# A change to a kernel

A Trainium2 kernel in raw Bass. Each change is traced through the code before it is run; then its result is given, and at the end why.

## The inputs

From the reference program:

~~~python
kernel_name = 'mk_macaron_d2_jaxref_r8_26ffb4'
~~~

The reference program's inputs, by name, type and shape:

~~~text
L0_attn_hidden_states: float32 [16, 256, 128]
L0_attn_attention_mask: int32 [4, 512]
L0_attn_Wq: float32 [128, 128]
L0_attn_bq: float32 [128]
L0_attn_Wqa: float32 [128, 128]
L0_attn_bqa: float32 [128]
L0_attn_Wk: float32 [128, 128]
L0_attn_bk: float32 [128]
L0_attn_Wka: float32 [128, 128]
L0_attn_bka: float32 [128]
L0_attn_Wv: float32 [128, 128]
L0_attn_bv: float32 [128]
L0_attn_gamma: float32 [128]
L0_attn_beta: float32 [128]
L0_ffn_gate_w: float32 [16, 128]
L0_ffn_w_gate_up: float32 [16, 128, 128]
L0_ffn_w_down: float32 [16, 64, 128]
L0_ffn_shared_w_gate: float32 [352, 128]
L0_ffn_shared_w_up: float32 [352, 128]
L0_ffn_shared_w_down: float32 [128, 352]
L0_ffn_shared_gate_w: float32 [1, 128]
L1_attn_Wq: float32 [128, 128]
L1_attn_bq: float32 [128]
L1_attn_Wk: float32 [128, 128]
L1_attn_bk: float32 [128]
L1_ffn_Wr1: float32 [64, 128]
L1_ffn_br1: float32 [64]
L1_ffn_Wr2: float32 [8, 64]
L1_ffn_br2: float32 [8]
L1_ffn_W1: float32 [8, 512, 128]
L1_ffn_b1: float32 [8, 512]
L1_ffn_W2: float32 [8, 128, 512]
L1_ffn_b2: float32 [8, 128]
~~~

## The kernel

This version passes the check below. Parts that the changes do not touch are left out, as marked.

~~~python
import math
from contextlib import ExitStack
import concourse.bass as bass
from concourse import mybir
ALU = mybir.AluOpType
ACT = mybir.ActivationFunctionType
F32 = mybir.dt.float32
F32R = mybir.dt.float32r
AX_X = mybir.AxisListType.X
P = 128
D = 128
TILES = 4
GTOK = TILES * P
SEQ = 256
GROUPS = 8
E0, F0 = 16, 64
PAIRS = E0 // 2
SHARED = 352
SH_ROWS = [128, 128, 96]
N0 = PAIRS + len(SH_ROWS)
E1, H1 = 8, 512
CH1 = H1 // P
N1 = E1 * CH1
RING = 4
LO = 32
HI_BY_ACT = (1, 3)
EPS = 1e-5
BIG = 1.0e30
INV = float(D) ** -0.5
C_G, C_H, C_D = 0, E0 * F0, 2 * E0 * F0
C_SG = C_D + PAIRS * D
C_SU, C_SD = C_SG + SHARED, C_SG + 2 * SHARED
W0_COLS = C_SD + len(SH_ROWS) * D
W1_COLS = E1 * H1
EIGHTH = W1_COLS // GROUPS
W0_PARTS = 4
W0_PART = W0_COLS // W0_PARTS
SMALL = [
# ... lines 39 to 44 left out
FIRST_SMALL = P + E0 + 1 + TILES * E0
SMALL_AT = {}
SMALL_COLS = 0
# ... lines 48 to 50 left out
def program(nc, x_in, small_in, sel_in, w0_in, w1_in, w2_in, out):
    x_dram = x_in.rearrange("a (b p) d -> p (a b) d", p=P)
    out_dram = out.rearrange("a (b p) d -> p (a b) d", p=P)
    with ExitStack() as ctx:
        def sb(name, shape, dt=F32):
            return ctx.enter_context(nc.sbuf_tensor(name, shape, dt))
        def sem(name):
            return ctx.enter_context(nc.semaphore(name))
        X = sb("x_sb", [P, GROUPS * TILES, D])
        small = sb("small_sb", [P, SMALL_COLS])
        def split_weights(name, cols):
            high = sb(name + "_high", [P, cols], F32R)
            with nc.sbuf_tensor(name + "_raw", [P, cols], F32) as raw:
                pass
            return high, sb(name + "_low", [P, cols], F32R), raw
# ... lines 66 to 69 left out
        with nc.sbuf_tensor("attn", [P, 2, RING, GTOK], F32) as attn:
# ... lines 71 to 73 left out
        with nc.sbuf_tensor("sel_raw", [64, PAIRS + 1 + E1, P], F32) as sel_raw:
# ... lines 75 to 99 left out
        bank = [ctx.enter_context(nc.psum_tensor(f"bank{i}", [P, GTOK], F32)) for i in range(8)]
        GATE, UP = bank[0:2], bank[2:4]
        RINGB = [bank[0], bank[1], bank[2], bank[7]]
        YB = [bank[3], bank[4]]
        Y0, CB, TB, RB = bank[4], bank[5], bank[6], bank[6]
        CB2 = [bank[5], bank[7]]
        def cst(name, rows=P):
            a, w = SMALL_AT[name]
            return small[0:rows, a:a + w]
        ident = cst("ident")
        B_ROWS = SMALL_AT["bqa_row"][0]
# ... lines 111 to 121 left out
        s_ct = sem("s_comb_transposed_copied")
        s_yT, s_xo = sem("s_yT"), sem("s_x_updated_by_ffn")
        s_oT = sem("s_out_transposed")
        r0 = {n: sem("s0_" + n) for n in ("chain", "logits", "d", "exp", "comb", "combT")}
# ... lines 126 to 130 left out
        ROUTE, WIDTH = (r0, r1), (E0 + 1, E1)
        A0N = ("ln", "ln_of_1", "one", "two", "ve1", "rstd1", "ve2", "rstd2", "xn", "T", "hT", "q", "k", "qt", "v", "qT", "kT", "l1",
               "d1", "vc", "e1", "wq", "pool", "mixed", "l2", "mixt", "d2", "e2", "w2", "pk")
        a0 = {n: sem("a0_" + n) for n in A0N}
        A1N = ("ln", "ln_of_1", "one", "two", "ve1", "rstd1", "xn", "xnc", "T", "xT", "q", "k", "qT", "kT", "s", "nmax", "e", "a",
               "aT", "aTc", "o")
        a1 = {n: sem("a1_" + n) for n in A1N}
        block = ctx.enter_context(nc.Block())
        def tile_of(g, j):
            return X[:, bass.ds(g * TILES + j, 1), :]
        def group_of(g):
            return X[:, bass.ts(g, TILES), :]
        def t4(ap):
            return ap.rearrange("p (j d) -> p j d", j=TILES)
        def over(col, n):
            return col.unsqueeze(2).broadcast_to([P, TILES, n])
        def down_w(w, k):
            if k < PAIRS:
                return w[:, C_D + k * D:C_D + (k + 1) * D]
            s = k - PAIRS
            return w[0:SH_ROWS[s], C_SD + s * D:C_SD + (s + 1) * D]
        def up_w(w, k, gate):
            if k < PAIRS:
                a = (C_G if gate else C_H) + k * P
                return w[:, a:a + P]
            s = k - PAIRS
            a = (C_SG if gate else C_SU) + s * P
            return w[:, a:a + SH_ROWS[s]]
        def rows(k):
            return P if k < PAIRS else SH_ROWS[k - PAIRS]
        class Chain:
            def __init__(self, eng, s, base, n=0):
                self.eng, self.s, self.base, self.n = eng, s, base, n
            def mark(self, ins):
                self.n += 1
                ins.then_inc(self.s, 1)
            def need(self):
                self.eng.wait_ge(self.s, self.base + self.n)
        def ffn_groups(eng, f, kind, occ, back, finish, then=None, to=None):
            def after(m, r, g, p):
                return (kind, m + 1, r + 1, g + 1, 1 - p)
            back(8 * f, 8 * occ, 0, 0, after(8 * f, 8 * occ, 0, 0), None)
            with eng.Fori(0, GROUPS // 2 - 1) as i:
                for p in (1, 0):
                    g = i * 2 + (2 - p)
                    back(g + 8 * f, g + 8 * occ, g, p, after(g + 8 * f, g + 8 * occ, g, p), None)
            last = (8 * f + GROUPS - 1, 8 * occ + GROUPS - 1, GROUPS - 1)
            back(*last, (GROUPS - 1) % 2, then, to)
            finish(*last)
        def attn_groups(eng, step, finish):
            step(0, 0, False, True)
            with eng.Fori(0, GROUPS // 2 - 2) as i:
                for p in (1, 0):
                    step(i * 2 + (2 - p), p, True, True)
            step(GROUPS - 3, 1, True, True)
            step(GROUPS - 2, 0, True, True)
            step(GROUPS - 1, (GROUPS - 1) % 2, True, False)
            finish(GROUPS - 1, (GROUPS - 1) % 2)
        THEN_FFN1 = (1, 2 * GROUPS, 0, 0, 0)
        def slot0(p, k):
            q = p * N0 + k
            return q % RING if q < 16 else (q - 16) % 3
        def soon0(p, k):
            return (p * N0 + k) % (2 * N0) in (0, 1, 2, 19, 20, 21)
        @block.sync
        def _(sp):
            sp.dma_start(X[:, 0:TILES, :], x_dram[:, 0:TILES, :]).then_inc(s_x0, 16)
            sp.dma_start(small[:, 0:FIRST_SMALL], small_in[:, 0:FIRST_SMALL]).then_inc(s_small, 16)
            for n in range(W0_PARTS):
                part = slice(n * W0_PART, (n + 1) * W0_PART)
                sp.dma_start(w0raw[:, part], w0_in[:, part]).then_inc(s_raw[n], 16)
                if n == 1:
                    sp.dma_start(sel_raw[:], sel_in).then_inc(s_sel_raw, 16)
            sp.dma_start(X[:, TILES:, :], x_dram[:, TILES:, :]).then_inc(s_x1, 16)
            sp.dma_start(small[:, FIRST_SMALL:], small_in[:, FIRST_SMALL:]).then_inc(s_small2, 16)
            sp.dma_start(w1raw[:], w1_in).then_inc(s_raw1, 16)
            sp.dma_start(w2raw[:], w2_in).then_inc(s_raw2, 16)
            with sp.Fori(0, GROUPS) as g:
                sp.wait_ge(s_xo, g + 3 * GROUPS + 2)
                sp.dma_start(out_dram[:, bass.ts(g, TILES), :], group_of(g)).then_inc(s_out, 16)
            sp.wait_ge(s_out, 16 * GROUPS)
        @block.gpsimd
        def _(pool):
            nc.gpsimd.memset(mhalf[:], -0.5).then_inc(s_mhalf, 1)
            nc.gpsimd.memset(euler[:], math.e).then_inc(s_mhalf, 1)
            pool.wait_ge(s_mhalf, 2)
            def power(s_in, s_done, n, p):
                pool.wait_ge(s_in, n + 1)
                nc.gpsimd.tensor_tensor(rstd[:, p, :], ve[:, p, :], mhalf[:], ALU.pow).then_inc(s_done, 1)
            def route_exp(kind, r):
                s = ROUTE[kind]
                src, dst = ((gates[:, 0], gates[:, 1]), (rt[:, 0, 0:TILES * E1], rt[:, 1, 0:TILES * E1]))[kind]
                pool.wait_ge(s["d"], r + 1)
                nc.gpsimd.tensor_tensor(dst, euler[:, 0:src.shape[1]], src, ALU.pow).then_inc(s["exp"], 1)
            def ffn0(m, r, g, p, nxt, to):
                for k in range(N0):
                    if k == 7 and nxt:
                        route_exp(nxt[0], nxt[2])
                    if k == 0 and nxt:
                        power(s_ve, s_rstd, m + 1, 1 - p)
                    if k in (6, 10) and to == 0:
                        ve_n, rstd_n = ("ve1", "rstd1") if k == 6 else ("ve2", "rstd2")
                        power(a0[ve_n], a0[rstd_n], 0, 0)
                        power(a0[ve_n], a0[rstd_n], 1, 1)
                    M, n = rows(k), slot0(p, k)
                    pool.wait_ge(s_uh, r * N0 + k + 1)
                    nc.gpsimd.tensor_tensor(lo[0:M, n, :], work[0:M, 1, n, :], hi[0:M, n, :].bitcast(F32), ALU.subtract).then_inc(s_ul, 1)
            def add_term(r, e):
                pool.wait_ge(s1_term, r * E1 + e + 1)
                if e > 1:
                    pool.wait_ge(s1_acc, r * (E1 - 1) + e - 1)
                nc.gpsimd.tensor_tensor(yT[:], yT[:], term[:, e % 2, :], ALU.add).then_inc(s1_acc, 1)
            def ffn1(m, r, g, p, nxt, to):
                if not (isinstance(g, int) and g == 0):
                    add_term(r - 1, E1 - 1)
                for e in range(1, E1 - 1):
                    if e == 3 and nxt:
                        route_exp(1, r + 1)
                    if e == 1 and nxt:
                        power(s_ve, s_rstd, m + 1, 1 - p)
                    if e == 1 and to == 1:
                        power(a1["ve1"], a1["rstd1"], 0, 0)
                        power(a1["ve1"], a1["rstd1"], 1, 1)
                    add_term(r, e)
            def finish1(m, r, g):
                add_term(r, E1 - 1)
            def front0(m, r, g, p):
                power(s_ve, s_rstd, m, p)
                route_exp(0, r)
            none = lambda *a: None
            def step0(n, p, second, norm):
                if norm and second:
                    power(a0["ve2"], a0["rstd2"], n + 1, 1 - p)
                for k, (wl, raw, wh) in enumerate(((w1l, w1raw, w1h), (w2l, w2raw, w2h))):
                    pool.wait_ge(s_w12h, n * 2 + k + 1)
                    part = bass.ts(n, EIGHTH)
                    nc.gpsimd.tensor_tensor(wl[:, part], raw[:, part], wh[:, part].bitcast(F32),
                                            ALU.subtract).then_inc(s_w12l, 1)
                if norm:
                    if isinstance(n, int) and n == GROUPS - 2:
                        power(s_ve, s_rstd, GROUPS, 0)
                    else:
                        power(a0["ve1"], a0["rstd1"], n + 2, p)
            def step1(n, p, second, norm):
                if norm and second:
                    power(a1["ve1"], a1["rstd1"], n + 1, 1 - p)
                elif not norm:
                    power(s_ve, s_rstd, 3 * GROUPS, 0)
            front0(0, 0, 0, 0)
            ffn_groups(pool, 0, 0, 0, ffn0, none, to=0)
            attn_groups(pool, step0, lambda n, p: route_exp(0, GROUPS))
            ffn_groups(pool, 1, 0, 1, ffn0, none, then=THEN_FFN1)
            ffn_groups(pool, 2, 1, 0, ffn1, finish1, to=1)
            attn_groups(pool, step1, lambda n, p: route_exp(1, GROUPS))
            ffn_groups(pool, 3, 1, 1, ffn1, finish1)
        @block.scalar
        def _(act):
            A = nc.scalar.activation
            def w0_high(n):
                part = slice(n * W0_PART, (n + 1) * W0_PART)
                act.wait_ge(s_raw[n], 16)
                A(w0h[:, part], w0raw[:, part], ACT.Copy).then_inc(s_wh, 1)
            def take_xT(m, p):
                act.wait_ge(s_T, m + 1)
                A(xT[:, p, :], TB[:], ACT.Copy)
                A(xh[:, p, :], TB[:], ACT.Copy).then_inc(s_xh, 1)
            def take_comb(s, r, m, p):
                act.wait_ge(s["combT"], r + 1)
                A(combT[:, p, :], RB[0:64, :], ACT.Copy).then_inc(s_ct, 1)
            def hidden(r):
                act.wait_ge(r1["hid"], r + 1)
                A(hr[0:64, :], RB[0:64, :], ACT.Gelu, bias=cst("br1", 64)).then_inc(r1["gelu"], 1)
            def front0(m, r, g, p):
                w0_high(0)
                w0_high(1)
                take_xT(m, p)
                act.wait_ge(s_sel_raw, 16)
                A(sel[:], sel_raw[:], ACT.Copy).then_inc(s_sel, 1)
                w0_high(2)
                w0_high(3)
                take_comb(r0, r, m, p)
            def ahead0(n, p):
                act.wait_ge(a0["T"], n + 1)
                A(xT[:, p, :], bank[6 + p][:], ACT.Identity, bias=cst("beta"), scale=cst("gamma")).then_inc(a0["hT"], 1)
            def ahead1(n, p):
                act.wait_ge(a1["T"], n + 1)
                A(xT[:, p, :], bank[6 + p][:], ACT.Copy).then_inc(a1["xT"], 1)
            def take_y(r):
                act.wait_ge(s_dn, r * N0)
                A(yT[:], Y0[:], ACT.Copy).then_inc(s_yT, 1)
            def back0(m, r, g, p, nxt, to):
                def high(k):
                    M, n = rows(k), slot0(p, k)
                    act.wait_ge(s_u, r * N0 + k + 1)
                    if soon0(p, k) and not (isinstance(g, int) and g == 0 and k < 3):
                        act.wait_ge(s_dn, r * N0 + k - 2)
                    A(hi[0:M, n, :], work[0:M, 1, n, :], ACT.Copy).then_inc(s_uh, 1)
                kind, mn, rn, gn, pn = nxt or (None,) * 5
                for k in range(N0):
                    M = rows(k)
# ... lines 331 to 336 left out
                    if nxt and k == 4:
                        take_xT(mn, pn)
                    if kind == 1 and k == 6:
                        hidden(rn)
                    if nxt and k == 10:
                        take_comb(ROUTE[kind], rn, mn, pn)
                high(N0 - 1)
                if to == 0:
                    ahead0(0, 0)
            def finish0(m, r, g):
                take_y(r + 1)
            def back1(m, r, g, p, nxt, to):
                for kk in range(N1):
                    e, c = divmod(kk, CH1)
                    act.wait_ge(s1_up, r * N1 + kk + 1)
                    b = small[:, SMALL_AT["b1"][0] + kk:SMALL_AT["b1"][0] + kk + 1]
                    A(work[:, 0, kk % RING, :], RINGB[kk % RING][:], ACT.Gelu, bias=b).then_inc(s1_he, 1)
                    if c in HI_BY_ACT:
                        A(hi[:, kk % RING, :], RINGB[kk % RING][:], ACT.Gelu, bias=b).then_inc(s1_hiA, 1)
                    if c == 2:
                        act.wait_ge(s1_cbp, r * E1 + e + 1)
                        A(comb_bc[:, e % 2, :], CB[:], ACT.Copy).then_inc(s1_cb, 1)
                    if nxt and kk == 11:
                        take_xT(m + 1, 1 - p)
                    if to == 1 and kk == 11:
                        ahead1(0, 0)
                    if nxt and kk == 16:
                        hidden(r + 1)
                    if nxt and kk == 30:
                        take_comb(r1, r + 1, m + 1, 1 - p)
            none = lambda *a: None
            def attn0():
                def softmax_exp(n, d, e, p):
                    act.wait_ge(a0[d], n + 1)
                    for j in range(TILES):
                        cols = slice(j * D, (j + 1) * D)
                        ins = A(work[:, p, 1, cols], bank[p][:, cols], ACT.Exp, bias=mx[:, p, j:j + 1], scale=INV,
                                accum_out=rsum[:, p, j:j + 1])
                    ins.then_inc(a0[e], 1)
# ... lines 376 to 394 left out
                def finish(n, p):
                    softmax_exp(n, "d2", "e2", p)
                    take_comb(r0, GROUPS, GROUPS, 0)
# ... lines 398 to 400 left out
            def attn1():
                def transposed(n, p):
                    act.wait_ge(a1["aT"], n + 1)
                    A(attn[:, 1, 2 * p, :], bank[2 + p][:], ACT.Copy)
                    A(attn[:, 1, 2 * p + 1, :], bank[6 + p][:], ACT.Copy).then_inc(a1["aTc"], 1)
                def step(n, p, second, norm):
# ... lines 407 to 410 left out
                    if second:
                        transposed(n - 1, 1 - p)
                    else:
                        ahead1(n + 1, 1 - p)
                    act.wait_ge(a1["xn"], n + 1)
# ... lines 416 to 428 left out
                def finish(n, p):
                    transposed(n, p)
                    hidden(GROUPS)
                    take_comb(r1, GROUPS, 3 * GROUPS, 0)
# ... lines 433 to 436 left out
            act.wait_ge(s_hr1, 1)
            ffn_groups(act, 0, 0, 0, back0, finish0, to=0)
            attn0()
            ffn_groups(act, 1, 0, 1, back0, finish0, then=THEN_FFN1)
            ffn_groups(act, 2, 1, 0, back1, none, to=1)
            attn1()
            ffn_groups(act, 3, 1, 1, back1, none)
        @block.tensor
        def _(pe):
            MM = nc.tensor.matmul
            def three(dst, w_hi, w_lo, x_hi, x_lo, start, stop):
                MM(dst, w_hi, x_hi, start=start, stop=False)
                MM(dst, w_hi, x_lo, start=False, stop=False)
                return MM(dst, w_lo, x_hi, start=False, stop=stop)
            def transpose4(dst, src, n=P):
                for j in range(TILES):
                    last = nc.tensor.transpose(dst[0:n, j * P:(j + 1) * P], src(j), ident)
                return last
            def is_first(g):
                return isinstance(g, int) and g == 0
            def front_T(m, p):
                pe.wait_ge(s_xn, m + 1)
                transpose4(TB, lambda j: xn[:, p, j, :]).then_inc(s_T, 1)
            def logits0(m, r, p):
                pe.wait_ge(s_xl, m + 1)
                for j in range(TILES):
                    last = MM(RB[:, j * 32:j * 32 + E0 + 1], xT[:, p, j * P:(j + 1) * P], cst("gate0"),
                              start=True, stop=True)
                last.then_inc(r0["logits"], 1)
            def comb_T(s, r):
                pe.wait_ge(s["comb"], r + 1)
                transpose4(RB, lambda j: cm[:, j, :].bitcast(F32)).then_inc(s["combT"], 1)
            def out_T(s, count):
                pe.wait_ge(s, count)
                transpose4(TB, lambda j: yT[:, j * P:(j + 1) * P]).then_inc(s_oT, 1)
            def ahead(s, n, p):
                pe.wait_ge(s["xn"], n + 1)
                transpose4(bank[6 + p], lambda j: xn[:, p, j, :]).then_inc(s["T"], 1)
            def hidden(m, r, p):
                pe.wait_ge(s_xl, m + 1)
                MM(RB[0:64, :], cst("wr1"), xT[:, p, :], start=True, stop=True).then_inc(r1["hid"], 1)
            def logits1(r):
                pe.wait_ge(r1["gelu"], r + 1)
                for j in range(TILES):
                    last = MM(RB[:, j * 32:j * 32 + E1], hr[0:65, j * P:(j + 1) * P], cst("wr2", 65),
                              start=True, stop=True)
                last.then_inc(r1["logits"], 1)
            def up0(m, r, p, k):
                if k >= N0:
                    return up0(m + 1, r + 1, 1 - p, k - N0)
                M = rows(k)
# ... lines 488 to 497 left out
            def spread0(m, r, p, k):
                if k >= N0:
                    return spread0(m + 1, r + 1, 1 - p, k - N0)
                if k > PAIRS:
                    return
                if k == 0:
                    pe.wait_ge(s_ct, m + 1)
                if k >= 2:
                    pe.wait_ge(s_u, r * N0 + k - 1)
                elif not is_first(r):
                    pe.wait_ge(s_u, (r - 1) * N0 + PAIRS if k == 0 else r * N0)
                MM(CB2[(p + k) % 2][:], sel[:, k, :], combT[:, p, :], start=True, stop=True).then_inc(s_cb, 1)
            def down0(r, p, k):
                M, n = rows(k), slot0(p, k)
                if k == 0 and not is_first(r):
                    pe.wait_ge(s_yT, r)
                pe.wait_ge(s_ul, r * N0 + k + 1)
                three(Y0[:], down_w(w0h, k), down_w(w0l, k), hi[0:M, n, :], lo[0:M, n, :],
                      k == 0, k == N0 - 1).then_inc(s_dn, 1)
            def front0(m, r, g, p):
                front_T(m, p)
                logits0(m, r, p)
                pe.wait_ge(s_wl, 2)
                up0(m, r, p, 0)
                up0(m, r, p, 1)
                comb_T(r0, r)
                pe.wait_ge(s_sel, 1)
                spread0(m, r, p, 0)
                pe.wait_ge(s_wl, W0_PARTS)
            def back0(m, r, g, p, nxt, to):
                kind, mn, rn, gn, pn = nxt or (None,) * 5
                last = N0 if kind == 0 else 0
                for k in range(N0):
                    if k + 1 < N0:
# ... lines 532 to 542 left out
                    if nxt and k == 2:
                        pe.wait_ge(s_xo, m + 1)
                        front_T(mn, pn)
                    if nxt and k == 4:
                        logits0(mn, rn, pn) if kind == 0 else hidden(mn, rn, pn)
                    if kind == 1 and k == 5:
                        logits1(rn)
                    if nxt and k == 9:
                        comb_T(ROUTE[kind], rn)
                if to == 0:
                    pe.wait_ge(s_xo, m + 1)
                    ahead(a0, 0, 0)
            def start_a0(n, p):
                pe.wait_ge(a0["hT"], n + 1)
                MM(bank[p][:], cst("wq"), xT[:, p, :], start=True, stop=True).then_inc(a0["q"], 1)
            def keys(n, p):
                MM(bank[2 + p][:], cst("wk"), xT[:, p, :], start=True, stop=True).then_inc(a0["k"], 1)
            def start_a1(n, p):
                pe.wait_ge(a1["xT"], n + 1)
                MM(bank[2 + p][:], cst("wk1"), xT[:, p, :], start=True, stop=True).then_inc(a1["k"], 1)
                if not (isinstance(n, int) and n < 2):
                    pe.wait_ge(a1["two"], n - 1)
                MM(bank[p][:], cst("wq1"), xT[:, p, :], start=True, stop=True).then_inc(a1["q"], 1)
            def finish0(m, r, g):
                down0(r, g % 2, N0 - 1)
                if m == GROUPS - 1:
                    pe.wait_ge(s_small2, 16)
                    pe.wait_ge(s_blo, 1)
                    start_a0(0, 0)
                    keys(0, 0)
                    pe.wait_ge(a0["hT"], 1)
                out_T(s_yT, r + 1)
            def up1(m, r, p, kk):
                if kk >= N1:
                    return up1(m + 1, r + 1, 1 - p, kk - N1)
                if kk == 0:
                    pe.wait_ge(s_xl, m + 1)
                ws = slice(kk * P, (kk + 1) * P)
                three(RINGB[kk % RING][:], w1h[:, ws], w1l[:, ws], xh[:, p, :], xl[:, p, :], True, True).then_inc(s1_up, 1)
            def start1(m, r, p):
                for kk in range(RING - 1):
                    up1(m, r, p, kk)
            def back1(m, r, g, p, nxt, to):
                def down(kk):
                    e, c = divmod(kk, CH1)
                    first = is_first(r)
                    if c == 0:
                        if e >= 1 or not first:
                            pe.wait_ge(s1_cb, r * E1 + e)
                        if e >= 2 or not first:
                            pe.wait_ge(s1_term, r * E1 + e - 1)
                        MM(CB[:], sel[:, PAIRS + 1 + e, :], combT[:, p, :], start=True, stop=True).then_inc(s1_cbp, 1)
                    ws = slice(kk * P, (kk + 1) * P)
                    pe.wait_ge(s1_lo, r * N1 + kk + 1)
                    last = three(YB[e % 2][:], w2h[:, ws], w2l[:, ws], hi[:, kk % RING, :], lo[:, kk % RING, :],
                                 c == 0, c == CH1 - 1)
                    if c == CH1 - 1:
                        last.then_inc(s1_Y, 1)
                if is_first(r):
                    start1(m, r, p)
                for kk in range(N1):
                    if kk + RING - 1 < N1 or nxt:
                        up1(m, r, p, kk + RING - 1)
                    if kk == 0:
                        pe.wait_ge(s_ct, m + 1)
                    down(kk)
                    if kk == 2 and not is_first(g):
                        out_T(s1_acc, r * (E1 - 1))
                    if nxt and kk == 8:
                        pe.wait_ge(s_xo, m + 1)
                        front_T(m + 1, 1 - p)
                    if to == 1 and kk == 8:
                        pe.wait_ge(s_xo, m + 1)
                        ahead(a1, 0, 0)
                    if nxt and kk == 12:
                        hidden(m + 1, r + 1, 1 - p)
                    if nxt and kk == 15:
                        logits1(r + 1)
                    if nxt and kk == 26:
                        comb_T(r1, r + 1)
            def finish1(m, r, g):
                if m == 3 * GROUPS - 1:
                    start_a1(0, 0)
                    pe.wait_ge(a1["xT"], 1)
                out_T(s1_acc, (r + 1) * (E1 - 1))
            def tok_major(dst, src, w, bias=None):
                if bias is not None:
                    row = brow[:, bias, :].unsqueeze(1).broadcast_to([64, TILES, D])
                    MM(dst[:], sel[:, PAIRS + 1, :], row, start=True, stop=False)
                for j in range(TILES):
                    last = MM(dst[:, j * D:(j + 1) * D], src[:, j * P:(j + 1) * P], w, start=(bias is None),
                              stop=(bias is None or j == TILES - 1))
                return last
            def attn0():
                tri0, tri1 = cst("tri0"), cst("tri1")
                def w(p, j):
                    return work[:, p, 2, j * D:(j + 1) * D]
                def pool(n, p):
                    pe.wait_ge(a0["wq"], n + 1)
                    pe.wait_ge(a0["kT"], n + 1)
                    for b in (0, 1):
                        MM(bank[2 + p][:, b * SEQ:(b + 1) * SEQ], w(p, 2 * b), tri0, start=True, stop=False)
                        last = MM(bank[2 + p][:, b * SEQ + P:(b + 1) * SEQ], w(p, 2 * b + 1), tri1, start=False, stop=True)
                    last.then_inc(a0["pool"], 1)
                def mixed_keys(n, p):
                    pe.wait_ge(a0["mixed"], n + 1)
                    mixed = attn[:, 1, p, :]
                    tok_major(bank[p], mixed, cst("wka"), 1).then_inc(a0["l2"], 1)
                    transpose4(bank[4 + p], lambda j: mixed[:, j * P:(j + 1) * P]).then_inc(a0["mixt"], 1)
                def pool_keys(n, p):
                    pe.wait_ge(a0["w2"], n + 1)
                    dst = lambda j: bank[2 + p][:, j * D:(j + 1) * D]
                    for b in (0, 1):
                        MM(dst(2 * b), tri0[:, 0:P], w(p, 2 * b), start=True, stop=True)
                        MM(dst(2 * b + 1), tri0[:, P:SEQ], w(p, 2 * b), start=True, stop=False)
                        last = MM(dst(2 * b + 1), tri1, w(p, 2 * b + 1), start=False, stop=True)
                    last.then_inc(a0["pk"], 1)
                def step(n, p, second, norm):
                    if not is_first(n):
                        start_a0(n, p)
                    if second:
# ... lines 664 to 666 left out
                        keys(n, p)
                    else:
                        ahead(a0, n + 1, 1 - p)
                    pe.wait_ge(a0["qT"], n + 1)
# ... lines 671 to 674 left out
                    if is_first(n):
                        pe.wait_ge(s_xo, GROUPS + 1)
                    tok_major(bank[6 + p], xT[:, p, :], cst("wv"), 2).then_inc(a0["v"], 1)
                    if second:
                        if norm:
                            ahead(a0, n + 1, 1 - p)
                        else:
                            pe.wait_ge(a0["vc"], n)
                            front_T(GROUPS, 0)
                        pool_keys(n - 1, 1 - p)
                def finish(n, p):
                    pool(n, p)
                    logits0(GROUPS, GROUPS, 0)
                    mixed_keys(n, p)
                    pe.wait_ge(a0["two"], 4 * n)
                    up0(GROUPS, GROUPS, 0, 0)
                    pool_keys(n, p)
                    comb_T(r0, GROUPS)
                    pe.wait_ge(a0["two"], 4 * GROUPS)
                    up0(GROUPS, GROUPS, 0, 1)
                    spread0(GROUPS, GROUPS, 0, 0)
                attn_groups(pe, step, finish)
            def attn1():
                def weights_T(n, p):
                    pe.wait_ge(a1["a"], n + 1)
                    for j in range(TILES):
                        for h in (0, 1):
                            at = (j % 2) * SEQ + h * P
                            last = nc.tensor.transpose(bank[2 + 4 * h + p][:, j * P:(j + 1) * P],
                                                       work[:, p, 2 + j // 2, at:at + P], ident)
                    last.then_inc(a1["aT"], 1)
                def apply(n, p):
                    pe.wait_ge(a1["aTc"], n + 1)
                    pe.wait_ge(a1["xnc"], n + 1)
                    v = lambda j: comb_bc[:, p, j * D:(j + 1) * D]
                    for j in range(TILES):
                        b = j // 2
                        dst = bank[p][:, j * D:(j + 1) * D]
                        MM(dst, ident, v(j), start=True, stop=False)
                        for h in (0, 1):
                            last = MM(dst, attn[:, 1, 2 * p + h, j * P:(j + 1) * P], v(2 * b + h),
                                      start=False, stop=(h == 1))
                    last.then_inc(a1["o"], 1)
                def step(n, p, second, norm):
                    if not is_first(n):
                        start_a1(n, p)
                    if second:
                        weights_T(n - 1, 1 - p)
                    else:
                        ahead(a1, n + 1, 1 - p)
                    pe.wait_ge(a1["qT"], n + 1)
# ... lines 726 to 731 left out
                    if second:
                        apply(n - 1, 1 - p)
                        if norm:
                            ahead(a1, n + 1, 1 - p)
                        else:
                            front_T(3 * GROUPS, 0)
                def finish(n, p):
                    weights_T(n, p)
                    hidden(3 * GROUPS, GROUPS, 0)
                    pe.wait_ge(a1["two"], n)
                    up1(3 * GROUPS, GROUPS, 0, 0)
                    apply(n, p)
                    logits1(GROUPS)
                    pe.wait_ge(a1["two"], GROUPS)
                    up1(3 * GROUPS, GROUPS, 0, 1)
                    up1(3 * GROUPS, GROUPS, 0, 2)
                    comb_T(r1, GROUPS)
# ... lines 749 to 751 left out
            pe.wait_ge(s_hr1, 1)
            ffn_groups(pe, 0, 0, 0, back0, finish0, to=0)
            attn0()
            ffn_groups(pe, 1, 0, 1, back0, finish0, then=THEN_FFN1)
            pe.wait_ge(s_w12l, 2 * GROUPS)
            ffn_groups(pe, 2, 1, 0, back1, finish1, to=1)
            attn1()
            ffn_groups(pe, 3, 1, 1, back1, finish1)
        @block.vector
        def _(dve):
            V = nc.vector
            V.memset(hr[64:65, :], 1.0).then_inc(s_hr1, 1)
            V.memset(cm[:].bitcast(F32), 0.0).then_inc(s_xo, 1)
            def w0_low(n):
                part = slice(n * W0_PART, (n + 1) * W0_PART)
                dve.wait_ge(s_wh, n + 1)
                V.tensor_tensor(w0l[:, part], w0raw[:, part], w0h[:, part].bitcast(F32), ALU.subtract).then_inc(s_wl, 1)
            dve.wait_ge(s_small, 16)
            dve.wait_ge(s_x0, 16)
            dve.wait_ge(s_xo, 1)
            def variance(ch, src, p):
                for j in range(TILES):
                    last = V.bn_stats(st[:, p, j, :], src(j))
                ch.mark(last)
                yield
                ch.need()
                V.memset(hold[:, p:p + 1], 0.0)
                for j in range(TILES):
                    last = V.bn_aggr(mv[:, p, j, :], st[:, p, j, :])
                ch.mark(last)
                yield
                ch.need()
            def plus_eps(p):
                return V.tensor_scalar(ve[:, p, :], mv[:, p, :, 1], EPS, None, ALU.add)
            def normed(src, p):
                for j in range(TILES):
                    last = V.tensor_scalar(xn[:, p, j:j + 1, :], src(j), mv[:, p, j, 0:1], rstd[:, p, j:j + 1],
                                           ALU.subtract, ALU.mult)
                return last
            def stats(ch, m, g, p):
                yield from variance(ch, lambda j: tile_of(g, j), p)
                plus_eps(p).then_inc(s_ve, 1)
            def norm_of(m, g, p):
                dve.wait_ge(s_rstd, m + 1)
                normed(lambda j: tile_of(g, j), p).then_inc(s_xn, 1)
            def split(m, p):
                dve.wait_ge(s_xh, m + 1)
                V.tensor_tensor(xl[:, p, :], TB[:], xh[:, p, :].bitcast(F32), ALU.subtract).then_inc(s_xl, 1)
            def tab(i, w):
                return rt[:, i, 0:TILES * w].rearrange("p (j e) -> p j e", j=TILES)
            def route_max(ch, s, r, E, w):
# ... lines 803 to 810 left out
                if w > E:
                    ch.mark(ins)
                    yield
                    ch.need()
                else:
                    ins.then_inc(s["d"], 1)
                    yield
                    dve.wait_ge(s["d"], r + 1)
            def route_top2(ch, s, r, E, w):
# ... lines 820 to 833 left out
                if w > E:
                    V.tensor_reduce(gates[:, 0, 0:TILES], tab(4, E), AX_X, ALU.max).then_inc(s["d"], 1)
                    yield
                    dve.wait_ge(s["d"], r + 1)
                else:
                    ch.mark(V.tensor_reduce(gates[:, 0, 0:TILES], tab(4, E), AX_X, ALU.max))
                    yield
# ... lines 841 to 853 left out
            def comb_parts(ch, s, src, w):
                ch.mark(V.tensor_scalar(cm[:, :, 0:w], src, 0.5, None, ALU.mult))
                yield
                ch.need()
                V.scalar_tensor_tensor(cm[:, :, LO:LO + w], src, 0.5, cm[:, :, 0:w].bitcast(F32), ALU.mult,
                                       ALU.subtract).then_inc(s["comb"], 1)
# ... lines 860 to 897 left out
                ch.need()
                ch.mark(V.tensor_tensor(tab(7, E1), tab(4, E1), over(rmx[:, 6, :], E1), ALU.mult))
                yield
                ch.need()
                yield from comb_parts(ch, r1, tab(7, E1), E1)
                assert ch.n == K1C, ch.n
            def all_of(steps):
                for _ in steps:
                    pass
            def add_out(g, n):
                dve.wait_ge(s_oT, n)
                V.tensor_tensor(group_of(g), group_of(g), t4(TB[:]), ALU.add).then_inc(s_xo, 1)
            def front0(m, r, g, p):
                ch = Chain(dve, r0["chain"], r * K0C)
                all_of(stats(ch, m, g, p))
                w0_low(0)
                norm_of(m, g, p)
                w0_low(1)
                split(m, p)
                routing = route0(ch, r)
                some(routing, 8)
                w0_low(2)
                all_of(routing)
                w0_low(3)
                dve.wait_ge(s_x1, 16)
            def norm_chain(s, n, count, done=0):
                if isinstance(n, int) and n == 1:
                    return Chain(dve, s["ln_of_1"], 0, done)
                return Chain(dve, s["ln"], 0 if isinstance(n, int) and n == 0 else (n - 1) * count, done)
            def layer_norms(n, p):
                yield from norms_head(n, p)
                yield
                yield from norms_rest(n, p)
            def norms_head(n, p):
                yield from variance(norm_chain(a0, n, 5), lambda j: tile_of(n, j), p)
                plus_eps(p).then_inc(a0["ve1"], 1)
            def norms_rest(n, p):
                ch = norm_chain(a0, n, 5, 2)
                dve.wait_ge(a0["rstd1"], n + 1)
                ch.mark(normed(lambda j: tile_of(n, j), p))
                yield
                ch.need()
                yield from variance(ch, lambda j: xn[:, p, j, :], p)
                plus_eps(p).then_inc(a0["ve2"], 1)
                yield
                dve.wait_ge(a0["rstd2"], n + 1)
                normed(lambda j: xn[:, p, j:j + 1, :], p).then_inc(a0["xn"], 1)
            def layer_norm(n, p):
                ch = norm_chain(a1, n, 2)
                yield from variance(ch, lambda j: tile_of(n, j), p)
                plus_eps(p).then_inc(a1["ve1"], 1)
                yield
                dve.wait_ge(a1["rstd1"], n + 1)
                normed(lambda j: tile_of(n, j), p).then_inc(a1["xn"], 1)
            def some(steps, n):
                for _ in range(n):
                    next(steps, None)
            def back0(m, r, g, p, nxt, to):
                kind, mn, rn, gn, pn = nxt or (None,) * 5
                if nxt:
                    ch = Chain(dve, ROUTE[kind]["chain"], rn * (K0C, K1C)[kind])
                    ahead = stats(ch, mn, gn, pn)
                    routing = (route0, route1)[kind](ch, rn)
                for k in range(N0):
                    M, n = rows(k), slot0(p, k)
                    S, U = work[0:M, 0, n, :], work[0:M, 1, n, :]
                    dve.wait_ge(s_silu, r * N0 + k + 1)
                    dve.wait_ge(s_up, r * N0 + k + 1)
                    V.tensor_tensor(S, S, UP[(p + k) % 2][0:M, :], ALU.mult).then_inc(s_t, 1)
                    if nxt:
                        if k <= 1:
                            some(ahead, 1)
                        if k >= 6 + kind:
                            some(routing, 2)
                    dve.wait_ge(s_cb, r * (PAIRS + 1) + min(k, PAIRS) + 1)
                    dve.wait_ge(s_t, r * N0 + k + 1)
                    if soon0(p, k) and not (isinstance(g, int) and g == 0 and k < 3):
                        dve.wait_ge(s_ul, r * N0 + k - 2)
                    V.tensor_tensor(U, S, CB2[(p + min(k, PAIRS)) % 2][0:M, :], ALU.mult).then_inc(s_u, 1)
                    if nxt and k == 0:
                        all_of(ahead)
                    if nxt and k == 1:
                        norm_of(mn, gn, pn)
                    if k == 2 and (not isinstance(g, int) or g > 0):
                        add_out(g - 1, m)
                    if nxt and k == 4:
                        split(mn, pn)
                    if nxt and k >= 5 + kind:
                        some(routing, 2 if kind == 0 else 3)
                    if nxt and k == 9:
                        all_of(routing)
                    if to == 0 and k == 2:
                        norms = in_turns(layer_norms(0, 0), layer_norms(1, 1))
                        dve.wait_ge(s_xo, m + 1)
                    if to == 0 and k >= 3:
                        some(norms, 2)
            def finish(m, r, g):
                add_out(g, m + 1)
            def back1(m, r, g, p, nxt, to):
                NA = len(HI_BY_ACT)
                ND = CH1 - NA
                seen_a = seen_d = 0
                if nxt:
                    ch = Chain(dve, r1["chain"], (r + 1) * K1C)
                    ahead = stats(ch, m + 1, g + 1, 1 - p)
                    routing = route1(ch, r + 1)
                for kk in range(N1):
                    e, c = divmod(kk, CH1)
                    he, h, l = work[:, 0, kk % RING, :], hi[:, kk % RING, :], lo[:, kk % RING, :]
                    dve.wait_ge(s1_he, r * N1 + kk + 1)
                    if c in HI_BY_ACT:
                        seen_a += 1
                        dve.wait_ge(s1_hiA, r * (E1 * NA) + seen_a)
                    else:
                        seen_d += 1
                        V.tensor_scalar(h, he, 1.0, None, ALU.mult).then_inc(s1_hiD, 1)
                        if nxt and 3 <= kk <= 7:
                            next(ahead, None)
                        if nxt and kk >= 17:
                            next(routing, None)
                        dve.wait_ge(s1_hiD, r * (E1 * ND) + seen_d)
                    V.tensor_tensor(l, he, h.bitcast(F32), ALU.subtract).then_inc(s1_lo, 1)
                    if c == 3 and e:
                        weigh(r, e - 1)
                    if kk == 1 and (not isinstance(g, int) or g > 0):
                        weigh(r - 1, E1 - 1)
                    if kk == 5 and (not isinstance(g, int) or g > 0):
                        add_out(g - 1, m)
                    if to == 1 and kk == 5:
                        norms = in_turns(layer_norm(0, 0), layer_norm(1, 1))
                        dve.wait_ge(s_xo, m + 1)
                    if to == 1 and 6 <= kk <= 8:
                        some(norms, 2)
                    if to == 1 and kk == 9:
                        all_of(norms)
                    if nxt and kk == 7:
                        all_of(ahead)
                    if nxt and kk == 9:
                        norm_of(m + 1, g + 1, 1 - p)
                    if nxt and kk == 13:
                        split(m + 1, 1 - p)
                    if nxt and 17 <= kk < 27:
                        next(routing, None)
                    if nxt and kk == 27:
                        all_of(routing)
            def finish1(m, r, g):
                weigh(r, E1 - 1)
                finish(m, r, g)
            def weigh(r, e):
                dve.wait_ge(s1_Y, r * E1 + e + 1)
                dve.wait_ge(s1_cb, r * E1 + e + 1)
                if e >= 3:
                    dve.wait_ge(s1_acc, r * (E1 - 1) + e - 2)
                dst = term[:, e % 2, :] if e else yT[:]
                b = SMALL_AT["b2"][0] + e
                V.scalar_tensor_tensor(dst, YB[e % 2][:], small[:, b:b + 1], comb_bc[:, e % 2, :], ALU.add,
                                       ALU.mult).then_inc(s1_term, 1)
            def first_norm(m, r, p):
                first = 0 if m == GROUPS else 1
                ch = Chain(dve, ROUTE[first]["chain"], r * (K0C, K1C)[first])
                yield from stats(ch, m, 0, p)
                yield
                norm_of(m, 0, p)
            def in_turns(*all_steps):
                left = list(all_steps)
                while left:
                    for steps in list(left):
                        if next(steps, all_steps) is all_steps:
                            left.remove(steps)
                        else:
                            yield
            def attn0():
                s = a0
                def maximum(ch, n, p, lsem, dsem):
                    dve.wait_ge(s[lsem], n + 1)
                    ch.mark(V.tensor_reduce(mx[:, 2 + p, :], t4(bank[p][:]), AX_X, ALU.max))
                    yield
                    ch.need()
                    V.tensor_scalar(mx[:, p, :], mx[:, 2 + p, :], -INV, None, ALU.mult).then_inc(s[dsem], 1)
                def weights(ch, n, p, esem, bysem, wsem):
                    dve.wait_ge(s[esem], n + 1)
                    ch.mark(V.reciprocal(rinv[:, p, :], rsum[:, p, :]))
                    yield
                    ch.need()
                    dve.wait_ge(s[bysem], n + 1)
                    for j in range(TILES):
                        cols = slice(j * D, (j + 1) * D)
                        last = V.scalar_tensor_tensor(work[:, p, 2, cols], work[:, p, 1, cols], rinv[:, p, j:j + 1],
                                                      bank[4 + p][:, cols], ALU.mult, ALU.mult)
                    last.then_inc(s[wsem], 1)
                def mix(n, p):
                    dve.wait_ge(s["pool"], n + 1)
                    V.tensor_tensor(attn[:, 1, p, :], bank[2 + p][:], attn[:, 0, 2 + p, :], ALU.mult)\
                        .then_inc(s["mixed"], 1)
                def update(ch, n, p):
                    dve.wait_ge(s["vc"], n + 1)
                    dve.wait_ge(s["pk"], n + 1)
                    ch.mark(V.tensor_tensor(term[:, p, :], bank[2 + p][:], comb_bc[:, p, :], ALU.mult))
                    yield
                    ch.need()
                    ch.mark(V.tensor_tensor(group_of(n), group_of(n), t4(term[:, p, :]), ALU.add))
                def step(n, p, second, norm):
                    one, two = Chain(dve, s["one"], n * 2), Chain(dve, s["two"], (n - 1) * 4)
                    norms = norms_rest(n + 1, 1 - p) if second and norm else iter(())
                    some(norms, 1)
                    if second:
                        mix(n - 1, 1 - p)
                    some(norms, 3)
                    if second:
                        all_of(maximum(two, n - 1, 1 - p, "l2", "d2"))
                    all_of(maximum(one, n, p, "l1", "d1"))
                    all_of(norms)
                    if not norm:
                        norm_of(GROUPS, 0, 0)
                    if second:
                        all_of(weights(two, n - 1, 1 - p, "e2", "mixt", "w2"))
                    all_of(weights(one, n, p, "e1", "qt", "wq"))
                    if norm:
                        first = isinstance(n, int) and n == GROUPS - 2
                        all_of(stats(Chain(dve, r0["chain"], GROUPS * K0C), GROUPS, 0, 0) if first else norms_head(n + 2, p))
                    else:
                        split(GROUPS, 0)
                    if second:
                        all_of(update(two, n - 1, 1 - p))
                        two.need()
                def finish(n, p):
                    two = Chain(dve, s["two"], n * 4)
                    routing = route0(Chain(dve, r0["chain"], GROUPS * K0C, 2), GROUPS)
                    mix(n, p)
                    some(routing, 4)
                    all_of(maximum(two, n, p, "l2", "d2"))
                    some(routing, 5)
                    all_of(weights(two, n, p, "e2", "mixt", "w2"))
                    all_of(routing)
                    all_of(update(two, n, p))
                    two.need()
                attn_groups(dve, step, finish)
            def attn1():
                s = a1
                def maximum(ch, n, p):
                    dve.wait_ge(s["s"], n + 1)
                    for b in (0, 1):
                        last = V.tensor_reduce(mx[:, 2 + p, 2 * b:2 * b + 2],
                                               bank[4 * b + p][:].rearrange("q (j t) -> q j t", j=2), AX_X, ALU.max)
                    ch.mark(last)
                    yield
                    ch.need()
                    V.tensor_scalar(mx[:, p, :], mx[:, 2 + p, :], -INV, None, ALU.mult).then_inc(s["nmax"], 1)
# ... lines 1146 to 1161 left out
                def update(n, p):
                    dve.wait_ge(s["o"], n + 1)
                    V.tensor_tensor(group_of(n), group_of(n), t4(bank[p][:]), ALU.add).then_inc(s["two"], 1)
                def step(n, p, second, norm):
                    one = Chain(dve, s["one"], n * 4)
                    norms = first_norm(3 * GROUPS, GROUPS, 0)
                    if norm:
                        norms = layer_norm(n + 1, 1 - p) if second else iter(())
                    some(norms, 3)
                    all_of(maximum(one, n, p))
                    all_of(norms)
                    if second:
                        update(n - 1, 1 - p)
# ... lines 1175 to 1177 left out
                def finish(n, p):
                    routing = route1(Chain(dve, r1["chain"], GROUPS * K1C, 2), GROUPS)
                    update(n, p)
                    all_of(routing)
                    dve.wait_ge(s["two"], n + 1)
# ... lines 1183 to 1187 left out
            V.tensor_tensor(low, small[LO:64, B_ROWS:B_ROWS + 3 * D], low.bitcast(F32), ALU.subtract).then_inc(s_blo, 1)
            ffn_groups(dve, 0, 0, 0, back0, finish, to=0)
            dve.wait_ge(s_xo, 1 + GROUPS)
            attn0()
            ffn_groups(dve, 1, 0, 1, back0, finish, then=THEN_FFN1)
            dve.wait_ge(s_xo, 1 + 2 * GROUPS)
            ffn_groups(dve, 2, 1, 0, back1, finish1, to=1)
            dve.wait_ge(s_xo, 1 + 3 * GROUPS)
            attn1()
            ffn_groups(dve, 3, 1, 1, back1, finish1)
K0C, K1C = 18, 17
def kernel(**inputs):
# ... lines 1200 to 1204 left out
    def col(v):
        out = np.zeros((P, 1), np.float32)
        out[:v.shape[0], 0] = v
        return out
    def block_of(v, width):
        out = np.zeros((P, width), np.float32)
        out[:v.shape[0], :v.shape[1]] = v
        return out
    tok = np.arange(SEQ)
    mean_to = (tok[:, None] <= tok[None, :]) / (tok[None, :] + 1.0)
    tie = np.tile(np.arange(E0, 0, -1, dtype=np.float32), TILES)
# ... lines 1216 to 1256 left out
    args = [nc.dram_tensor(n, v.shape, mb.dt.from_np(v.dtype), kind="ExternalInput").ap() for n, v in arrays.items()]
    args.append(nc.dram_tensor("out", arrays["x"].shape, F32, kind="ExternalOutput").ap())
# ... lines 1259 to 1262 left out
~~~

## The check

Each version is built for the chip and then run in the instruction-level simulator with its race detector on. The run must end, and the outputs must be finite and agree with the reference within bounds. A version can fail by a data race, a semaphore race, a deadlock, NaN or inf, wrong values, a read of memory that it has not written, or a refusal by the build. The simulator fills memory that was never written with NaN and refuses most reads of bytes that still belong to an earlier tile.

## Change 1, to the kernel above

~~~diff
--- before.py
+++ after.py
@@ -226,10 +226,10 @@
                 for k in range(N0):
                     if k == 7 and nxt:
                         route_exp(nxt[0], nxt[2])
-                    if k == 0 and nxt:
+                    if k == 1 and nxt:
                         power(s_ve, s_rstd, m + 1, 1 - p)
-                    if k in (6, 10) and to == 0:
-                        ve_n, rstd_n = ("ve1", "rstd1") if k == 6 else ("ve2", "rstd2")
+                    if k in (5, 10) and to == 0:
+                        ve_n, rstd_n = ("ve1", "rstd1") if k == 5 else ("ve2", "rstd2")
                         power(a0[ve_n], a0[rstd_n], 0, 0)
                         power(a0[ve_n], a0[rstd_n], 1, 1)
                     M, n = rows(k), slot0(p, k)
@@ -965,10 +965,14 @@
                     dve.wait_ge(s_up, r * N0 + k + 1)
                     V.tensor_tensor(S, S, UP[(p + k) % 2][0:M, :], ALU.mult).then_inc(s_t, 1)
                     if nxt:
-                        if k <= 1:
+                        if k == 0:
                             some(ahead, 1)
+                        if k == 2:
+                            norm_of(mn, gn, pn)
                         if k >= 6 + kind:
                             some(routing, 2)
+                    if to == 0 and 6 <= k < N0 - 1:
+                        some(norms, 1)
                     dve.wait_ge(s_cb, r * (PAIRS + 1) + min(k, PAIRS) + 1)
                     dve.wait_ge(s_t, r * N0 + k + 1)
                     if soon0(p, k) and not (isinstance(g, int) and g == 0 and k < 3):
@@ -976,8 +980,6 @@
                     V.tensor_tensor(U, S, CB2[(p + min(k, PAIRS)) % 2][0:M, :], ALU.mult).then_inc(s_u, 1)
                     if nxt and k == 0:
                         all_of(ahead)
-                    if nxt and k == 1:
-                        norm_of(mn, gn, pn)
                     if k == 2 and (not isinstance(g, int) or g > 0):
                         add_out(g - 1, m)
                     if nxt and k == 4:
@@ -986,11 +988,11 @@
                         some(routing, 2 if kind == 0 else 3)
                     if nxt and k == 9:
                         all_of(routing)
-                    if to == 0 and k == 2:
+                    if to == 0 and k == 0:
                         norms = in_turns(layer_norms(0, 0), layer_norms(1, 1))
                         dve.wait_ge(s_xo, m + 1)
-                    if to == 0 and k >= 3:
-                        some(norms, 2)
+                    if to == 0:
+                        some(norms, 1 if k < N0 - 1 else 2)
             def finish(m, r, g):
                 add_out(g, m + 1)
             def back1(m, r, g, p, nxt, to):
~~~

### Trace

1. The diff, hunk by hunk.
 - Pool `ffn0`, first edit: `power(s_ve, s_rstd, m + 1, 1 - p)` moves from k == 0 to k == 1. It touches `ve`, `rstd`, `s_ve`, `s_rstd`.
 - Pool `ffn0`, second edit: the `ve1`/`rstd1` powers of `to == 0` move from k == 6 to k == 5. The `ve2`/`rstd2` pair stays at 10.
 - Vector `back0`, first half of an iteration: `some(ahead, 1)` now runs only at k == 0. `norm_of` now runs at k == 2, between the S and U multiplies. A new `some(norms, 1)` runs for `to == 0` and 6 <= k < 10.
 - Vector `back0`, second half: the `norm_of` at k == 1 is gone.
 - Vector `back0`, tail: creation of `norms` and `dve.wait_ge(s_xo, m + 1)` move from k == 2 to k == 0. The advance is now one step per k, and two at k == 10.

2. Pool power at k == 1. `stats` takes three advances: bn_stats, then bn_aggr, then `plus_eps(p).then_inc(s_ve, 1)`.
 - At k == 0 the vector queue does the first by `some(ahead, 1)`, and the rest by `all_of(ahead)` after U(0). So `s_ve` reaches m + 2 without any wait on Pool's k == 1 work. The dropped `some(ahead, 1)` at k == 1 acted on an exhausted generator.
 - Pool reaches its k == 1 power after lo(0), which waits `s_uh >= r*11 + 1`. That follows U(0) through ACT.
 - U(0) is ahead of the new `norm_of` on the vector queue, so the chain U(0), hi(0), lo(0), power, norm has no visible loop.

3. Does `norm_of` at k == 2 close a loop with PE?
 - PE at k == 2 runs `pe.wait_ge(s_xo, m + 1)` and then `front_T`, which waits `s_xn >= mn + 1`.
 - On the vector queue the norm comes before U(2) and before `add_out(g - 1, m)`, which supplies that `s_xo` value for g > 0. Both PE waits are met in vector order.
 - U(2) may also wait on `s_ul >= r*11 + 0`, which covers only earlier work.
 - `norm_of` reads `rstd[:, pn]` behind `s_rstd >= m + 2`. It reads `mv[:, pn]`, written by the bn_aggr that `ch.need()` already awaited. It writes `xn[:, pn]`, whose previous reader was a much earlier transpose. Nothing wrong appears in this move.

4. Where does the `to == 0` path run? In the vector program only `ffn_groups(dve, 0, 0, 0, back0, finish, to=0)` passes it, and only the final `back(*last, ...)` receives it. There last = (7, 7, 7), so m = 7, r = 7, g = 7, p = 1, and nxt is None.

5. The moved wait: `if to == 0 and k == 0:` then `dve.wait_ge(s_xo, m + 1)`, which is `s_xo >= 8`. Has `s_xo` reached 8 when the vector queue comes to it?
 - The printed increments are one from `V.memset(cm[:].bitcast(F32), 0.0).then_inc(s_xo, 1)` and one from each `add_out`. All of them sit on the vector engine.
 - In `back0`, `add_out(g - 1, m)` runs at k == 2 for g > 0.
 - Group 0 adds nothing, since its g is the int 0. `s_xo` = 1 after it.
 - Group 1 (loop trip i = 0, p = 1), k == 2: `add_out(0, 1)`, giving 2.
 - Group 2: `add_out(1, 2)`, giving 3. A middle trip, group 4: `add_out(3, 4)`, giving 5.
 - Group 6 (i = 2, p = 0), the last in the loop: `add_out(5, 6)`, giving 7.
 - Group 7 at k == 0: the value is 7 and the wait asks for 8.
 - The eighth increment is `add_out(6, 7)`, issued at k == 2 of this same group, later on the same vector queue. The diff leaves that line as context, so it did not move with the wait.

6. Could some other increment supply the missing one?
 - Before this point the vector program also runs `front0`. It has no `add_out` and waits only on `s_x1` at its end. `finish` issues `add_out(7, 8)` only after `back`.
 - The counts elsewhere agree with one per group: `dve.wait_ge(s_xo, 1 + GROUPS)` asks for 9 after eight groups, and `1 + 2 * GROUPS` asks for 17 later. The final output wait for g = 7 asks for 7 + 24 + 2 = 33 = 1 + 32.
 - An unseen extra increment would let PE's `s_xo >= m + 1` guard pass before the `add_out` it protects.
 - The printed Pool, ACT, PE and SP code only waits on `s_xo` or does not touch it. Parts of `attn0`, `attn1` and the routing are left out, but the attention phases come after this point. The ledger above leaves no room for a routing increment.

7. Was the old position satisfied? At k == 2 the body first ran `add_out(6, 7)`, raising `s_xo` to 8, and then waited for 8. The wait therefore relied on the increment just above it. With the wait two iterations earlier, the vector queue blocks on an increment that it must issue itself. VectorE's queue is strict FIFO by the Trainium skill's TensorE page, so the later add cannot overtake.

8. How the rest stops. The vector queue never issues S(1) of group 7, so `s_t` and `s_u` stop. ACT stops at `s_u` for k = 1, Pool at `s_uh` for k = 1 or at `a0["ve1"]`, and PE at a later ring or `s_ul` wait. SP stays at `s_xo >= 26`. None of these engines increments `s_xo`.

9. The remaining schedule, for completeness. Each `layer_norms` generator goes: bn_stats, bn_aggr, ve1, wait rstd1 and norm, bn_stats, bn_aggr, ve2, wait rstd2 and norm. `in_turns` alternates the two.
 - k = 0..5 would give six advances, the fifth and sixth raising ve1 to 1 and 2. Pool's k == 5 powers need those two, and the sixth comes after U(5), which does not need lo(5).
 - k = 6 would give advances 7 and 8, which need rstd1. That is available.
 - k = 7, 8 and 9 would give 9 to 14, ending with both ve2 increments before Pool's k == 10 powers.
 - k = 10 asks for two advances. The fifteenth `next` finishes generator 0, falls through to generator 1 and finishes it too. The step counts fit.

10. Weighing. The Pool moves, the `norm_of` move and the step counts hold up. The moved `s_xo` wait does not: in group 7 it asks for 8 at a value of 7, and its only source is two iterations behind it in the same in-order queue. No schedule avoids this, and no output can be complete before it. The forecast is a deadlock in the last group of the first FFN, found by the build or the simulator.

Verdict before the run: it deadlocks (chance of passing: 2 in 100).

### Result

The version deadlocked.

~~~text
DeadlockException: Deadlock detected!
simulate(): machine quiescent with 39 timeline(s) still parked — deadlock:
  core 0 I-1179: parked on SemWait { wait: SyncWait { sync_type: semaphore, id: 140, ant_name: Some("s0_scaled"), wait_mode: sem_ge_imm, wait_value: Some(79), wait_reg: None }, receive_overhead_ns: 8 }
  core 0 I-12651: parked on SemWait { wait: SyncWait { sync_type: semaphore, id: 129, ant_name: Some("s_x_updated_by_ffn"), wait_mode: sem_ge_reg, wait_value: None, wait_reg: Some("SP_tmp_68") }, receive_overhead_ns: 0 }
  core 0 I-242: parked on SemWait { wait: SyncWait { sync_type: semaphore, id: 141, ant_name: Some("s0_high"), wait_mode: sem_ge_imm, wait_value: Some(79), wait_reg: None }, receive_overhead_ns: 35 }
[cut]
~~~

## Trying a fix

Step 5 found it. "s0_scaled" and "s0_high" at 79 = 7*11 + 2 are likely ACT's and Pool's k == 1 waits; SP holds the "s_x_updated_by_ffn" wait. The message is cut before VectorE's. Groups 0 and 1 need only count 3, so waiting for m suffices.

~~~diff
--- before.py
+++ after.py
@@ -991,5 +991,5 @@
                     if to == 0 and k == 0:
                         norms = in_turns(layer_norms(0, 0), layer_norms(1, 1))
-                        dve.wait_ge(s_xo, m + 1)
+                        dve.wait_ge(s_xo, m)
                     if to == 0:
                         some(norms, 1 if k < N0 - 1 else 2)
~~~

In group 7 the wait now asks for 7, which `add_out(5, 6)` supplied. That covers the updates of groups 0 and 1, the only tiles that `norms` reads. The later `add_out(6, 7)` is ordered after the wait and writes another group. Sixteen advances still finish both generators, with the ve1 pair after U(5) and the ve2 pair after U(9). The remaining risk lies in the left-out lines and in the earlier norm writes, which the deadlock hid. Chance of passing: 88 in 100.

The patched version passed the check.

The run confirms that a wait for `m` ends the deadlock; it proves no moved hunk alone, and a chip was not tried. The patch cures the fault, adds no order and gives up no part of the change. The message names no engine for the two waits at 79, and the lines that declare `s_u` and `s_uh` are left out; PE's `spread0` at k == 3 asks `s_u` for 79 too. "the ve1 pair after U(5)" is false: the first comes after U(4), and the first ve2 before U(9).

## Why change 1 failed

The deciding rule comes from the code: an engine cannot pass a wait when the count it lacks comes only from its own later increment. Before the change, `add_out(6, 7)` stood above the wait on the same queue and protected it. The Trainium skill's TensorE page states that VectorE's queue is strict FIFO, so a chip would hang too (not run).

The trace in hindsight. Step 5 decided the verdict, and step 7 adds that the old wait leaned on the `add_out` printed just above it. Step 8's stop at `s_uh` for k = 1 holds, and the message settles its open choice for Pool: not `a0["ve1"]`. Step 6 argued around left-out lines, but the printed increments and later counts of 9, 17 and 33 carry it. The moves cleared in steps 2, 3 and 9 stand unchanged in the patched version, which passed with all of them together.

To carry over. When a wait is moved earlier on an in-order queue, count the semaphore at the new place and check whether the increment it needs is issued by the same engine further on. Then ask which tiles the guarded reads touch, since a lower count may be enough.
